# A change to a kernel

A Trainium2 kernel in raw Bass. Each change is traced through the code before it is run; then its result is given, and at the end why.

## The inputs

The reference program's inputs, by name, type and shape:

~~~text
L0_attn_u: float32 [8, 256, 256]
L0_attn_W_in: float32 [1160, 256]
L0_attn_conv_w: float32 [640, 4]
L0_attn_conv_b: float32 [640]
L0_attn_dt_bias: float32 [8]
L0_attn_A_log: float32 [8]
L0_attn_D_param: float32 [8]
L0_attn_norm_w: float32 [512]
L0_attn_W_out: float32 [256, 512]
L0_ffn_router_w: float32 [256, 8]
L0_ffn_gate_up_w: float32 [8, 256, 256]
L0_ffn_down_w: float32 [8, 128, 256]
L0_ffn_shared_gate_w: float32 [256, 128]
L0_ffn_shared_up_w: float32 [256, 128]
L0_ffn_shared_down_w: float32 [128, 256]
~~~

## The kernel

This version passes the check below. Parts that the changes do not touch are left out, as marked.

~~~python
from collections import namedtuple
from contextlib import ExitStack
import concourse.bass as bass
from concourse import mybir
F32 = mybir.dt.float32
F32R = mybir.dt.float32r
U32 = mybir.dt.uint32
ACT = mybir.ActivationFunctionType
ALU = mybir.AluOpType
P = 128
D = 256
KD = D // P
E = 8
I = 128
CG = 2 * I
H = 8
HD = 64
N = 64
DI = H * HD
KI = DI // P
TAPS = 4
SEQ = 256
G = 4
GT = G * P
NC = 5
EPS = 1e-5
ZC = D + H
# ... lines 28 to 34 stand in the diff
        return 5 + LATER.index(piece) % 2
    n = FIRST.index(piece)
    return 7 if n < 7 or n % 2 == 0 else 5
SH = -1
ORDER = [0, 1, 2, 3, 4, SH, 5, 6, 7]
NSTEP = len(ORDER)
AT_SH = ORDER.index(SH)
BEFORE = NSTEP - AT_SH
TURN, DOWN = 2, 4
def macaron_kernel(nc, u, wg_up, w_down, w_sh_gate, w_sh_up, w_sh_down, w_router, w_in_t, w_out_t,
                   conv_w, conv_b, dt_bias, a_log, d_param, norm_w, out):
    T = u.shape[0] // P
    NG = T // G
    LAST = BEFORE + NSTEP * T - 1
    EMPTY = [*range(1, BEFORE), BEFORE + NSTEP * (T - 1) + AT_SH]
    def real(q):
        return 0 <= q <= LAST and q not in EMPTY
    def count(q):
        if isinstance(q, int):
            return sum(real(k) for k in range(q + 1))
        return q + 2 - BEFORE
    u_v = u.rearrange("(t p) d -> p t d", p=P)
    out_v = out.rearrange("(t p) d -> p t d", p=P)
    with ExitStack() as ctx:
# ... lines 59 to 62 left out
        bank = [ctx.enter_context(nc.psum_tensor(f"bank{i}", [P, 512], F32)) for i in range(8)]
# ... lines 64 to 70 left out
        below = sb("below", [P, P])
        below_r = sb("below_r", [P, P], F32R)
        upto = sb("upto", [P, P])
        iota8 = sb("iota8", [P, E])
        half_neg = sb("half_neg", [P, G])
        cw, cb = sb("cw", [P, NC, TAPS]), sb("cb", [P, NC])
        nw = sb("nw", [P, KI])
        bias8, alog8, a8, d8 = sb("bias8", [P, H]), sb("alog8", [P, H]), sb("a8", [P, H]), sb("d8", [P, H])
# ... lines 79 to 82 left out
        M = sb("M", [P, 2, H, P])
        sil, hid = M[:, 0, 0:3, :], M[:, 0, 3:6, :]
# ... lines 85 to 97 left out
        zs = sb("zs", [P, 2, G, DI])
        COLS = CG + E
        SLOT = KD * COLS + D
        half = 2 * KI * GT // SLOT
        room = [xc[:].rearrange("p a b c -> p (a b c)"), zs[:].rearrange("p a b c -> p (a b c)")]
        slots = [room[i // half][:, (i % half) * SLOT:(i % half + 1) * SLOT] for i in range(2 * half)]
# ... lines 104 to 106 left out
        dtr = sb("dtr", [P, G, H])
        dtv, dtu, dtn = sb("dtv", [P, G, H]), sb("dtu", [P, G, H]), sb("dtn", [P, G, H])
        dtd, dts, dts2, dtq = sb("dtd", [P, G, H]), sb("dts", [P, G, H]), sb("dts2", [P, G, H]), sb("dtq", [P, G, H])
        dt = sb("dt", [P, 2, G, H])
        dA = sb("dA", [P, 2, G, H])
        dAh, dAl = sb("dAh", [P, 2, G, H], F32R), sb("dAl", [P, 2, G, H], F32R)
        rh, rl = sb("rh", [P, H, P], F32R), sb("rl", [P, H, P], F32R)
        edec = sb("edec", [P, 4, H])
        cbm = sb("cbm", [P, P])
# ... lines 116 to 123 left out
        x_in = [sem(f"x_in{i}") for i in range(NG)]
# ... lines 125 to 137 left out
        S = family("s", "stats var rstd xn nT nhi nlo conv acc tap xc z0 z0_out z1 zs dt dt_exp dA decay seg "
                   "misc xtok exp edec cbm M dec dtx xD btok dtxe y_mm carry state off off_mm y yoff yz sumsq vy ry yT yhi "
# ... lines 140 to 143 left out
        for e in range(1 + E):
            c0 = 0 if e == 0 else CG + E + (e - 1) * CG
            n = CG + E if e == 0 else CG
            chunks.append(("expert", e, c0, n))
        for c0 in range(0, NIN, COLS):
            chunks.append(("in", None, c0, min(COLS, NIN - c0)))
# ... lines 150 to 152 left out
        def load_chunk(sp, c):
            kind, e, c0, n = chunks[c]
# ... lines 155 to 172 left out
            elif kind == "in":
                sp.dma_start(raw1[r][:, :, 0:n], w_in_t.rearrange("(k p) f -> p k f", p=P)[:, :, c0:c0 + n]).then_inc(raw_in[r], 16)
            else:
                sp.dma_start(raw1[r][:, :, 0:D], w_out_t.rearrange("(k p) f -> p k f", p=P)[:, c0:c0 + KD, :]).then_inc(raw_in[r], 16)
# ... lines 177 to 187 left out
        def _(sp):
# ... lines 189 to 194 left out
            for i in range(1, NG):
# ... lines 196 to 203 left out
        def _(pool):
            pool.memset(ident[:], 0.0).then_inc(const_done, 1)
            pool.memset(upto[:], 0.0).then_inc(const_done, 1)
            pool.memset(below[:], 0.0).then_inc(const_done, 1)
# ... lines 208 to 211 left out
            pool.affine_select(out=upto[:], in_=upto[:], compare_op=ALU.is_gt, fill=1.0, base=0,
                               pattern=[[-1, P]], channel_multiplier=1).then_inc(const_done, 1)
            pool.affine_select(out=below[:], in_=below[:], compare_op=ALU.is_ge, fill=1.0, base=0,
# ... lines 215 to 228 left out
            def split_late(c):
                kind, _, c0, n = chunks[c]
                raw = raw1[c % NSLOT][:, :, 0:n]
                landed(pool, c)
                if kind == "in":
                    hi, lo = wih[:, :, c0:c0 + n], wil[:, :, c0:c0 + n]
                else:
                    hi, lo = woh[:, c0:c0 + KD, :], wol[:, c0:c0 + KD, :]
                    pool.wait_ge(par_in, 96)
                    for k in range(KD):
                        ins = pool.tensor_scalar(raw[:, k, :], raw[:, k, :], nw[:, c0 + k:c0 + k + 1], 0.0, ALU.mult,
                                                 ALU.add)
                    ins.then_inc(scaled, 1)
                    pool.wait_ge(scaled, c0 // KD + 1)
# ... lines 243 to 261 left out
            def decay(t):
                g, j = divmod(t, G)
                pool.wait_ge(S.dA, 2 * (g + 1))
                if t:
                    pool.wait_ge(S.seg, t)
                for r, a in ((rh, dAh), (rl, dAl)):
                    pool.tensor_tensor(r[:], upto[:].unsqueeze(1).broadcast_to([P, H, P]),
                                       as_f32(a[:, g % 2, j, :]).unsqueeze(2).broadcast_to([P, H, P]),
                                       ALU.mult).then_inc(S.decay, 1)
            def gate(t):
                g, j = divmod(t, G)
                pool.wait_ge(S.y, t + 1)
                if j == 0:
                    pool.wait_ge(S.zs, (G + 1) * (g + 1))
                if t % 2:
                    pool.wait_ge(S.off, t // 2 + 1)
                    pool.tensor_tensor(y, y, off, ALU.add).then_inc(S.yoff, 1)
                    pool.wait_ge(S.yoff, t // 2 + 1)
                if t >= 2:
                    pool.wait_ge(S.yT, t - 1)
                    pool.wait_ge(S.sumsq, t - 1)
                pool.tensor_tensor(yz[:, t % 2, :], y, zs[:, g % 2, j, :], ALU.mult).then_inc(S.yz, 1)
            def norm_root(t):
                pool.wait_ge(S.sumsq, t + 1)
                pool.tensor_scalar(vy[:, t % 2:t % 2 + 1], ss[:, t % 2:t % 2 + 1], 1.0 / DI, EPS,
                                   ALU.mult, ALU.add).then_inc(S.vy, 1)
                pool.wait_ge(S.vy, t + 1)
                if t >= 2:
                    pool.wait_ge(S.added, t - 1)
                pool.tensor_tensor(ry[:, t % 2:t % 2 + 1], vy[:, t % 2:t % 2 + 1], half_neg[:, 0:1],
                                   ALU.pow).then_inc(S.ry, 1)
            def scaled_inputs(t):
                pool.wait_ge(S.dtx, t + 1)
                pool.wait_ge(S.edec, t + 1)
                if t >= 2:
                    pool.wait_ge(S.carry, t // 2)
                pool.tensor_tensor(dtxe.rearrange("p (h d) -> p h d", h=H),
                                   dtx[:, t % 2, :].rearrange("p (h d) -> p h d", h=H),
                                   edec[:, t % 4, :].unsqueeze(2).broadcast_to([P, H, HD]),
                                   ALU.mult).then_inc(S.dtxe, 1)
            decay(0)
            decay(1)
            for t in range(T + 2):
                if t == T - 1:
                    for k in range(2):
# ... lines 307 to 318 stand in the diff
                for s in range(2):
                    root(FFN[1], 2 * i + s, s)
        @block.scalar
        def _(act):
            params = [(cw[:], conv_w), (cb[:], conv_b), (nw[:], norm_w),
                      (bias8[:], dt_bias.partition_broadcast(P)), (alog8[:], a_log.partition_broadcast(P)),
                      (d8[:], d_param.partition_broadcast(P))]
            for to, of in params:
                act.dma_start(to, of).then_inc(par_in, 16)
            def split_hi(e):
                landed(act, e)
                _, _, c0, n = chunks[e]
                act.activation(w1h[:, :, c0:c0 + n], raw1[e % NSLOT][:, :, 0:n], ACT.Copy).then_inc(w1_hi, 1)
            def x_hi(F, t, s):
                act.wait_ge(F.xT, t + 1)
                act.activation(xTh[:, s], bank[7][:, 0:D].rearrange("p (k n) -> p k n", k=KD),
                               ACT.Copy).then_inc(F.xhi, 1)
            def silu(F, q, r, t, s, e):
                act.wait_ge(F.gate_up, count(q))
                if not isinstance(q, int) or q >= 3:
                    act.wait_ge(F.hidden, count(q - 3))
                if e == SH:
# ... lines 341 to 386 left out
            def n_hi(g, pair):
                act.wait_ge(S.nT, 2 * g + pair + 1)
                if g:
                    act.wait_ge(S.conv, NC * g)
# ... lines 391 to 394 left out
            def conv_out(i):
                g, k = divmod(i, NC)
                c = CONV_ORDER[k]
                return xc[:, g % 2, c, :] if c < KI else bc[:]
            def conv_last(i):
                g, k = divmod(i, NC)
                c = CONV_ORDER[k]
                act.wait_ge(S.conv, i + 1)
                if g and c >= KI:
                    act.wait_ge(S.xc, NC * g)
                if g >= 2 and c < KI:
                    act.wait_ge(S.xtok, G * (g - 1))
                act.activation(conv_out(i), bank[piece_bank(g, f"c{k}")][:], ACT.Identity, scale=cw[:, c, TAPS - 1:TAPS],
                               bias=cb[:, c:c + 1]).then_inc(S.acc, 1)
            def conv_silu(i):
                g, k = divmod(i, NC)
                act.wait_ge(S.tap, (TAPS - 1) * (i + 1))
                if CONV_ORDER[k] < KI:
                    act.activation(conv_out(i), conv_out(i), ACT.Silu).then_inc(S.xc, 1)
                    return
                if g >= 2:
                    act.wait_ge(S.carry, G * (g - 1) // 2)
                    act.wait_ge(S.off_mm, G * (g - 1) // 2)
                    act.wait_ge(S.misc, G * (g - 1))
                act.activation(BT[:, g % 2, :], bc[0:N, :], ACT.Silu)
                act.activation(CT[:, g % 2, :], bc[N:P, :], ACT.Silu).then_inc(S.xc, 1)
            def z0_out(i):
                g, j = divmod(i, G)
                b = bank[piece_bank(g, f"z0{j}")]
                act.wait_ge(S.z0, i + 1)
                if j == 0 and g:
                    act.wait_ge(S.dt, DT_OPS * (g - 1) + 1)
                if j == 0 and g >= 2:
                    act.wait_ge(S.yz, G * (g - 1))
                act.activation(dtr[:, j, :], b[:, D:ZC], ACT.Copy)
                act.activation(zs[:, g % 2, j, 0:D], b[:, 0:D], ACT.Copy).then_inc(S.z0_out, 1)
            def z0_silu(g):
                act.wait_ge(S.z0_out, G * (g + 1))
                z = zs[:, g % 2, :, 0:D]
                act.activation(z, z, ACT.Silu).then_inc(S.zs, 1)
            def z1_silu(i):
                g, j = divmod(i, G)
                act.wait_ge(S.z1, i + 1)
                act.activation(zs[:, g % 2, j, D:DI], bank[piece_bank(g, f"z1{j}")][:, 0:D], ACT.Silu).then_inc(S.zs, 1)
            def dt_exp(g):
                act.wait_ge(S.dt, DT_OPS * g + 2)
                act.activation(dtu[:], dtn[:], ACT.Exp).then_inc(S.dt_exp, 1)
                if g == 0:
# ... lines 443 to 459 stand in the diff
            def square(t):
                act.wait_ge(S.yz, t + 1)
                if t >= 2:
                    act.wait_ge(S.vy, t - 1)
                if t:
                    act.wait_ge(S.sumsq, t)
                act.activation(sq, yz[:, t % 2, :], ACT.Square, accum_out=ss[:, t % 2:t % 2 + 1]).then_inc(S.sumsq, 1)
            def y_hi(t):
                act.wait_ge(S.yT, t + 1)
                if t:
                    act.wait_ge(S.o, t)
                act.activation(yTh[:], bank[turned_bank(t)][:].rearrange("p (k n) -> p k n", k=KI), ACT.Copy).then_inc(S.yhi, 1)
            def first_group(t, j):
                if t == T - 4 and j in (6, 8):
                    n_hi(0, (j - 6) // 2)
                if t in (T - 3, T - 2) and j in (6, 8):
                    z0_out(2 * (t - T + 3) + (j - 6) // 2)
                if t == T - 1 and j == 1:
                    dt_exp(0)
                if t == T - 1 and j in (2, 6):
                    conv_last((j - 2) // 4)
            def last_tile(t, j):
                if t == 0 and j == 0:
                    square(T - 1)
                if t == 0 and j == 3:
                    y_hi(T - 1)
            split_hi(0)
            x_hi(FFN[0], 0, 0)
            split_hi(1)
            first_step(FFN[0])
            ffn(FFN[0], first_group)
            conv_last(2)
# ... lines 492 to 501 stand in the diff
                g, j = divmod(t, G)
                more = g + 1 < NG
                c, z = NC * (g + 1), G * (g + 1)
                if t == T:
# ... lines 506 to 544 stand in the diff
        def _(dve):
            def split_lo(e):
                _, _, c0, n = chunks[e]
                dve.wait_ge(w1_hi, e + 1)
                dve.tensor_tensor(w1l[:, :, c0:c0 + n], raw1[e % NSLOT][:, :, 0:n], as_f32(w1h[:, :, c0:c0 + n]),
                                  ALU.subtract).then_inc(w1_lo, 1)
            def stats(F, t, s, ready):
                ready(t)
                dve.bn_stats(st6[:, s, :], x[:, bass.ds(t, 1), :].squeeze(1) if not isinstance(t, int) else x[:, t, :]).then_inc(F.stats, 1)
                dve.drain()
                dve.bn_aggr(mv[:, s, :], st6[:, s, :]).then_inc(F.stats, 1)
                dve.wait_ge(F.stats, 2 * t + 2)
                dve.tensor_scalar(ve[:, s:s + 1], mv[:, s, 1:2], EPS, None, ALU.add).then_inc(F.var, 1)
            def normal(F, t, s):
                dve.wait_ge(F.rstd, t + 1)
                if not isinstance(t, int) or t >= 2:
                    dve.wait_ge(F.xT, t - 1)
                src = x[:, bass.ds(t, 1), :].squeeze(1) if not isinstance(t, int) else x[:, t, :]
                dve.tensor_scalar(xn[:, s, :], src, mv[:, s, 0:1], rstd[:, s:s + 1], ALU.subtract,
                                  ALU.mult).then_inc(F.xn, 1)
            def x_lo(F, t, s):
                dve.wait_ge(F.xhi, t + 1)
# ... lines 567 to 646 left out
            dve.tensor_copy(below_r[:], below[:]).then_inc(const_done, 1)
            def first_ready(t):
# ... lines 649 to 652 left out
                if isinstance(t, int) and t == 2:
                    for i in range(1, NG):
                        dve.wait_ge(x_in[i], 16)
            def g_stats(g):
                for j in range(G):
                    dve.wait_ge(FFN[0].added, G * g + j + 1)
                    if g:
                        dve.wait_ge(S.xn, G * g)
                    dve.bn_stats(gst[:, j, :], x[:, G * g + j, :]).then_inc(S.stats, 1)
                for j in range(G):
                    dve.wait_ge(S.stats, 2 * G * g + G)
                    dve.bn_aggr(gmv[:, j, :], gst[:, j, :]).then_inc(S.stats, 1)
# ... lines 665 to 671 left out
            def n_lo(g, pair):
                dve.wait_ge(S.nhi, 2 * g + pair + 1)
                cols = slice(pair * 2 * P, (pair + 1) * 2 * P)
                dve.tensor_tensor(nTl[:, :, cols], bank[piece_bank(g, f"n{pair}")][:].rearrange("p (k n) -> p k n", k=KD),
                                  as_f32(nTh[:, :, cols]), ALU.subtract).then_inc(S.nlo, 1)
            def dt_steps(g, first, last):
                gp = g % 2
                a8_all = a8[:].unsqueeze(1).broadcast_to([P, G, H])
                for k in range(first, last):
                    if k and k <= DT_OPS:
                        dve.wait_ge(S.dt, DT_OPS * g + k)
                    if k == 0:
                        dve.wait_ge(S.z0_out, G * (g + 1))
                        dve.wait_ge(par_in, 96)
                        ins = dve.tensor_tensor(dtv[:], dtr[:], bias8[:].unsqueeze(1).broadcast_to([P, G, H]), ALU.add)
                    elif k == 1:
                        ins = dve.scalar_tensor_tensor(out=dtn[:], in0=dtv[:], scalar=-1.0, in1=dtv[:], op0=ALU.mult, op1=ALU.min)
                    elif k == 2:
                        dve.wait_ge(S.dt_exp, g + 1)
                        ins = dve.tensor_scalar(dtd[:], dtu[:], 2.0, None, ALU.add)
                    elif k == 3:
                        ins = dve.reciprocal(dtd[:], dtd[:])
                    elif k == 4:
                        ins = dve.tensor_tensor(dts[:], dtu[:], dtd[:], ALU.mult)
                    elif k == 5:
                        ins = dve.tensor_tensor(dts2[:], dts[:], dts[:], ALU.mult)
                    elif k == 6:
                        ins = dve.tensor_scalar(dtq[:], dts2[:], ATANH[0], None, ALU.mult)
                    elif k < 6 + len(ATANH):
                        ins = dve.scalar_tensor_tensor(out=dtq[:], in0=dtq[:], scalar=ATANH[k - 6], in1=dts2[:], op0=ALU.add,
                                                       op1=ALU.mult)
                    elif k == DT_OPS - 4:
                        ins = dve.scalar_tensor_tensor(out=dtq[:], in0=dtq[:], scalar=1.0, in1=dts[:], op0=ALU.add, op1=ALU.mult)
                    elif k == DT_OPS - 3:
                        ins = dve.tensor_scalar(dtv[:], dtv[:], 0.0, None, ALU.max)
                    elif k == DT_OPS - 2:
                        if g >= 2:
                            dve.wait_ge(S.misc, G * (g - 1))
                        ins = dve.scalar_tensor_tensor(out=dt[:, gp], in0=dtq[:], scalar=2.0, in1=dtv[:], op0=ALU.mult, op1=ALU.add)
                    elif k == DT_OPS - 1:
                        dve.wait_ge(a8_done, 1)
                        ins = dve.scalar_tensor_tensor(out=dA[:, gp], in0=dt[:, gp], scalar=-1.0, in1=a8_all, op0=ALU.mult,
                                                       op1=ALU.mult)
                    elif k == DT_OPS:
                        dve.tensor_copy(dAh[:, gp], dA[:, gp]).then_inc(S.dA, 1)
                        continue
                    else:
                        dve.wait_ge(S.dA, 2 * g + 1)
                        dve.tensor_tensor(dAl[:, gp], dA[:, gp], as_f32(dAh[:, gp]), ALU.subtract).then_inc(S.dA, 1)
                        continue
                    ins.then_inc(S.dt, 1)
            def tap(i, s):
                g, k = divmod(i, NC)
# ... lines 725 to 734 left out
            def conv(i):
                for s in range(1, TAPS):
                    tap(i, s)
            def heads(ap):
                return ap.rearrange("p (h d) -> p h d", h=H)
            def mix(t):
                g, j = divmod(t, G)
                dve.wait_ge(S.misc, t + 1)
                if t:
                    dve.wait_ge(S.M, 2 * t)
                dve.tensor_tensor(cbm[:], bank[3][:, 0:P], upto[:], ALU.mult).then_inc(S.cbm, 1)
                if t % 2 == 0:
                    if t:
                        dve.wait_ge(S.carry, t // 2)
                    dve.tensor_copy(Btok[:], bank[3][:, 256:256 + N]).then_inc(S.btok, 1)
                dve.wait_ge(S.cbm, t + 1)
                if t >= 2:
                    dve.wait_ge(S.y_mm, t - 1)
                for half in range(2):
                    dve.wait_ge(S.exp, 2 * t + half + 1)
                    hs = slice(4 * half, 4 * half + 4)
                    dve.tensor_tensor(M[:, t % 2, hs, :], M[:, t % 2, hs, :], cbm[:].unsqueeze(1).broadcast_to([P, 4, P]),
                                      ALU.mult).then_inc(S.M, 1)
# ... lines 758 to 760 left out
                dve.tensor_tensor(heads(dtx[:, t % 2, :]), heads(bank[2][:]),
                                  dt[:, g % 2, j, :].unsqueeze(2).broadcast_to([P, H, HD]), ALU.mult).then_inc(S.dtx, 1)
                if t >= 2:
                    dve.wait_ge(S.y, t - 1)
                dve.tensor_tensor(heads(xD[:, t % 2, :]), heads(bank[2][:]),
                                  d8[:].unsqueeze(2).broadcast_to([P, H, HD]), ALU.mult).then_inc(S.xD, 1)
            def sum_y(t):
                dve.wait_ge(S.y_mm, t + 1)
                dve.wait_ge(S.xD, t + 1)
                if t:
                    dve.wait_ge(S.yz, t)
                dve.tensor_tensor(y, bank[4][:], xD[:, t % 2, :], ALU.add).then_inc(S.y, 1)
                if t % 2:
                    dve.wait_ge(S.off_mm, t // 2 + 1)
                    dve.tensor_tensor(heads(off), heads(bank[7][:]), edec[:, t % 4, :].unsqueeze(2).broadcast_to([P, H, HD]),
                                      ALU.mult).then_inc(S.off, 1)
# ... lines 777 to 785 left out
            def first_group(t, j):
                if t == T - 4 and j == 0:
                    g_stats(0)
                if t == T - 4 and j == 4:
                    g_normal(0)
                if (t, j) in ((T - 4, 7), (T - 3, 0)):
                    n_lo(0, t - T + 4)
                if t == T - 3 and j == 4:
                    g_stats(1)
                if t == T - 3 and j == 7:
                    g_normal(1)
                if t == T - 1 and j == 0:
                    dt_steps(0, 0, 2)
                if t == T - 1 and 2 <= j < 5:
                    dt_steps(0, 2 + 6 * (j - 2), min(2 + 6 * (j - 1), DT_OPS + 2))
# ... lines 801 to 803 left out
                dve.wait_ge(S.added, t + 1)
            def last_tile(t, j):
                if t == 0 and j == 3:
                    y_lo(T - 1)
                if t == 0 and j == 6:
                    add_ssd(T - 1)
            stats(FFN[0], 0, 0, first_ready)
            split_lo(0)
            normal(FFN[0], 0, 0)
            stats(FFN[0], 1, 1, first_ready)
            x_lo(FFN[0], 0, 0)
            split_lo(1)
            hidden(FFN[0], 0, 0, 0, SH)
            split_lo(2)
            route(FFN[0], 0, 0)
            h_lo(FFN[0], 0, 0)
            shares(FFN[0], 0, 0)
            ffn(FFN[0], first_ready, first_group)
            for k in range(2, NC):
                conv(k)
            for t in range(T + 1):
# ... lines 825 to 855 stand in the diff
                if t == T:
                    hidden(FFN[1], 0, 0, 0, SH)
                    route(FFN[1], 0, 0)
                if t >= 2:
# ... lines 860 to 871 stand in the diff
            shares(FFN[1], 0, 0)
            ffn(FFN[1], second_ready, last_tile)
        @block.tensor
        def _(pe):
            def product(out_ap, lhs, rhs, first=True, last=True):
                pe.matmul(out_ap, lhs[0], rhs[0], start=first, stop=False)
                pe.matmul(out_ap, lhs[0], rhs[1], start=False, stop=False)
                return pe.matmul(out_ap, lhs[1], rhs[0], start=False, stop=last)
            def x_turn(F, t, s):
                pe.wait_ge(F.xn, t + 1)
                if not isinstance(t, int) or t >= 1:
                    pe.wait_ge(F.xlo, t)
                for k in range(KD):
                    ins = pe.transpose(bank[7][:, k * P:(k + 1) * P], xn[:, s, k * P:(k + 1) * P], ident[:])
                ins.then_inc(F.xT, 1)
            def gate_up(F, q, r, t, s, e):
                if not isinstance(q, int) or q >= 3:
                    pe.wait_ge(F.hidden, count(q - 3))
                pe.wait_ge(F.xlo, t + 1)
                if F is FFN[0] and isinstance(t, int) and t == 0:
                    pe.wait_ge(w1_lo, e + 2)
                c0, n = (0, CG + E) if e == SH else (CG + E + e * CG, CG)
                for k in range(KD):
                    ins = product(bank[1 + r % 3][:, 0:n], (xTh[:, s, k, :], xTl[:, s, k, :]),
                                  (w1h[:, k, c0:c0 + n], w1l[:, k, c0:c0 + n]), k == 0, k == KD - 1)
# ... lines 897 to 912 left out
            def ffn(F, beside):
                def tile(t, s):
                    q0 = t * NSTEP + BEFORE
                    last = isinstance(t, int) and t == T - 1
                    for j, e in enumerate(ORDER):
                        q, r = q0 + j, s * NSTEP + BEFORE + j
                        if j == 2 and not last:
                            if F is FFN[0] and isinstance(t, int) and t in (T - 3, T - 2):
                                pe.wait_ge(*[(S.nlo, 2), (S.z0_out, 2)][t - T + 3])
# ... lines 922 to 958 left out
            def reuse(b, sem_, value):
                if b in last_read:
                    pe.wait_ge(*last_read[b])
                last_read[b] = (sem_, value)
            def n_turn(g, pairs=(0, 1)):
                for pair in pairs:
                    b = piece_bank(g, f"n{pair}")
                    reuse(b, S.nlo, 2 * g + pair + 1)
                    pe.wait_ge(S.xn, G * g + 2 * pair + 2)
                    for k in range(KD):
                        for v in range(2):
                            c = k * 2 * P + v * P
                            ins = pe.transpose(bank[b][:, c:c + P], gxn[:, 2 * pair + v, k * P:(k + 1) * P], ident[:])
                    ins.then_inc(S.nT, 1)
            def conv_mm(i):
                g, k_ = divmod(i, NC)
                c0 = DI + H + CONV_ORDER[k_] * P
                pe.wait_ge(S.nlo, 2 * g + 2)
                b = piece_bank(g, f"c{k_}")
                reuse(b, S.tap, (TAPS - 1) * (i + 1))
                for k in range(KD):
                    ins = product(bank[b][:], (wih[:, k, c0:c0 + P], wil[:, k, c0:c0 + P]),
                                  (nTh[:, k, :], nTl[:, k, :]), k == 0, k == KD - 1)
                ins.then_inc(S.conv, 1)
            def z_mm(i, half):
                g, j = divmod(i, G)
# ... lines 985 to 991 stand in the diff
                                  k == 0, k == KD - 1)
# ... lines 993 to 1004 stand in the diff
                    hs = slice(4 * half, 4 * half + 4)
# ... lines 1006 to 1011 stand in the diff
                if j == 0:
                    pe.wait_ge(S.xc, NC * (g + 1))
                reuse(2, S.xD, t + 1)
# ... lines 1015 to 1021 stand in the diff
            def y_turn(t):
                pe.wait_ge(S.yz, t + 1)
                reuse(turned_bank(t), S.ylo, t + 1)
                for c in range(KI):
                    ins = pe.transpose(bank[turned_bank(t)][:, c * P:(c + 1) * P], yz[:, t % 2, c * P:(c + 1) * P], ident[:])
                ins.then_inc(S.yT, 1)
            def y_sum(t):
                g, j = divmod(t, G)
                pe.wait_ge(S.M, 2 * (t + 1))
                pe.wait_ge(S.dtx, t + 1)
                reuse(4, S.y, t + 1)
                for h in range(H):
                    ins = pe.matmul(bank[4][:, h * HD:(h + 1) * HD], M[:, t % 2, h, :], dtx[:, t % 2, h * HD:(h + 1) * HD],
                                    start=True, stop=True)
                ins.then_inc(S.y_mm, 1)
                if t % 2 == 0:
                    pe.wait_ge(S.dtxe, t // 2 + 1)
                    pe.wait_ge(S.btok, t // 2 + 1)
                    reuse(7, S.state, t // 2 + 1)
                    pe.matmul(bank[7][0:N, :], Btok[:], dtxe, start=True, stop=True).then_inc(S.carry, 1)
                else:
                    pe.wait_ge(S.state, t // 2 + 1)
                    reuse(7, S.off, t // 2 + 1)
                    pe.matmul(bank[7][:], CT[:, g % 2, j * P:(j + 1) * P], state[:], start=True, stop=True).then_inc(S.off_mm, 1)
            def o_mm(t):
                pe.wait_ge(S.ylo, t + 1)
                b = out_bank(t)
                reuse(b, S.added, t + 1)
# ... lines 1050 to 1052 left out
            def first_group(t, j):
# ... lines 1054 to 1060 left out
                if t in (T - 3, T - 2) and j in (5, 7):
                    pe.wait_ge(FFN[0].xlo, t + 2)
                    z_mm(2 * (t - T + 3) + (j - 5) // 2, 0)
                if t == T - 1 and j == 1:
                    conv_mm(0)
                if t == T - 1 and j == 5:
                    conv_mm(1)
                if t == T - 1 and j == 8:
                    conv_mm(2)
            def last_tile(t, j):
                if t == 0 and j == 2:
                    y_turn(T - 1)
                if t == 0 and j == 4:
                    o_mm(T - 1)
            pe.wait_ge(const_done, 8)
            x_turn(FFN[0], 0, 0)
            gate_up(FFN[0], 0, 0, 0, 0, SH)
            h_turn(FFN[0], 0, 0)
            ffn(FFN[0], first_group)
            segments(0)
            for k in range(3, NC):
                conv_mm(k)
            for j in range(G):
                z_mm(j, 1)
            for t in range(T + 1):
# ... lines 1086 to 1128 stand in the diff
                reuse(b, None, None)
            ffn(FFN[1], last_tile)
def kernel(L0_attn_u, L0_attn_W_in, L0_attn_conv_w, L0_attn_conv_b, L0_attn_dt_bias, L0_attn_A_log,
           L0_attn_D_param, L0_attn_norm_w, L0_attn_W_out, L0_ffn_router_w, L0_ffn_gate_up_w, L0_ffn_down_w,
           L0_ffn_shared_gate_w, L0_ffn_shared_up_w, L0_ffn_shared_down_w):
    import numpy as np
    import concourse.bacc as bacc
    from concourse.bass_utils import run_bass_kernel_spmd
    u = np.asarray(L0_attn_u)
    w_in = np.asarray(L0_attn_W_in)
    half = DI // 2
    arrays = {
        "u": u.reshape(-1, D),
        "wg_up": L0_ffn_gate_up_w,
        "w_down": L0_ffn_down_w,
        "w_sh_gate": L0_ffn_shared_gate_w,
        "w_sh_up": L0_ffn_shared_up_w,
        "w_sh_down": L0_ffn_shared_down_w,
        "w_router": L0_ffn_router_w,
        "w_in_t": np.concatenate([w_in[:half], w_in[-H:], w_in[half:-H]], axis=0).T,
        "w_out_t": np.asarray(L0_attn_W_out).T,
        "conv_w": np.asarray(L0_attn_conv_w).reshape(NC, P, TAPS).transpose(1, 0, 2),
        "conv_b": np.asarray(L0_attn_conv_b).reshape(NC, P).T,
# ... lines 1152 to 1166 left out
~~~

## The check

Each version is built for the chip and then run in the instruction-level simulator with its race detector on. The run must end, and the outputs must be finite and agree with the reference within bounds. A version can fail by a data race, a semaphore race, a deadlock, NaN or inf, wrong values, a read of memory that it has not written, or a refusal by the build. The simulator fills memory that was never written with NaN and refuses most reads of bytes that still belong to an earlier tile. The race detector takes semaphore waits and drains, with what follows from them, as order. Queue order serves between TensorE's matmuls and transposes, except in the row-tile case below; on another engine it does not order a compute instruction's write after an earlier compute instruction's read, whatever the distance. It also counts as data races, when nothing orders them, two engines on one PSUM bank and 32-partition quadrant, reads included; two matmuls from different row tiles of one tiling mode into one bank and quadrant; and two Pool instructions in which different Q7 cores both read or both write the same 16 partitions, the cores being counted from each operand's start partition. A wait on an engine's compute instruction covers its earlier compute instructions. Most reads of SBUF or PSUM bytes last written under another tensor's name are refused, padding included.

## Change 1, to the kernel above

~~~diff
--- before.py
+++ after.py
@@ -28,7 +28,7 @@
 CONV_ORDER = [4, 0, 1, 2, 3]
 DT_OPS = 17
 FIRST = ["n0", "n1", "z00", "z01", "z02", "z03", "c0", "c1", "c2", "c3", "c4", "z10", "z11", "z12", "z13"]
-LATER = ["n0", "n1", "z00", "z01", "c0", "z02", "z03", "c1", "c2", "c3", "c4", "z10", "z11", "z12", "z13"]
+LATER = ["n0", "n1", "c0", "z00", "z01", "z02", "z03", "c1", "c2", "c3", "c4", "z10", "z11", "z12", "z13"]
 ATANH = [1.0 / k for k in (15, 13, 11, 9, 7, 5, 3)]
 def piece_bank(g, piece):
     if g:
@@ -307,12 +307,12 @@
                         root(FFN[1], k, k)
                 if t >= 2:
                     norm_root(t - 2)
+                if 1 <= t <= T:
+                    gate(t - 1)
                 if t < T and t % 2 == 0:
                     scaled_inputs(t)
                 if t % G == 1 and t // G + 2 < NG:
                     group_root(t // G + 2)
-                if 1 <= t <= T:
-                    gate(t - 1)
                 if t + 2 < T:
                     decay(t + 2)
             with pool.Fori(1, T // 2) as i:
@@ -443,17 +443,17 @@
                     act.wait_ge(par_in, 16 * len(params))
                     act.activation(a8[:], alog8[:], ACT.Exp).then_inc(a8_done, 1)
             def decays(t):
+                act.wait_ge(S.seg, t + 1)
+                if t >= 2:
+                    act.wait_ge(S.y_mm, t - 1)
+                for half in range(2):
+                    act.activation(M[:, t % 2, half * 4:half * 4 + 4, :], bank[half][:].rearrange("p (h n) -> p h n", h=4),
+                                   ACT.Exp).then_inc(S.exp, 1)
                 act.wait_ge(S.dec, t + 1)
                 if t >= 4:
                     act.wait_ge(S.dtxe, t // 2 - 1)
                     act.wait_ge(S.off, t // 2 - 1)
-                act.activation(edec[:, t % 4, :], bank[3][:, P:P + H], ACT.Exp).then_inc(S.edec, 1)
-                act.wait_ge(S.seg, t + 1)
-                if t >= 2:
-                    act.wait_ge(S.y_mm, t - 1)
-                for half in range(2):
-                    act.activation(M[:, t % 2, half * 4:half * 4 + 4, :], bank[half][:].rearrange("p (h n) -> p h n", h=4),
-                                   ACT.Exp).then_inc(S.exp, 1)
+                act.activation(edec[:, t % 4, :], bank[4][:, 0:H], ACT.Exp).then_inc(S.edec, 1)
             def carried(t):
                 act.wait_ge(S.carry, t // 2 + 1)
                 act.activation(state[:], bank[7][0:N, :], ACT.Copy).then_inc(S.state, 1)
@@ -492,10 +492,10 @@
             decays(0)
             for k in range(3, NC):
                 conv_last(k)
-            z0_silu(0)
             conv_silu(0)
             for j in range(G):
                 z1_silu(j)
+            z0_silu(0)
             for k in range(1, NC):
                 conv_silu(k)
             for t in range(T + 1):
@@ -506,39 +506,44 @@
                     x_hi(FFN[1], 0, 0)
                 if t >= 2:
                     square(t - 2)
+                if t % 2 and t <= T:
+                    carried(t - 1)
                 if more and j == 0:
                     n_hi(g + 1, 0)
                     n_hi(g + 1, 1)
-                if more and j == 1:
-                    z0_out(z + 2)
-                    z0_out(z + 3)
-                    dt_exp(g + 1)
-                if more and j == 2:
-                    conv_last(c + 2)
-                if more and j == 3:
-                    z0_silu(g + 1)
-                    for k in range(NC - 1):
-                        conv_silu(c + k)
-                    z1_silu(z)
-                if t >= 2:
-                    y_hi(t - 2)
-                if more and j == 3:
-                    conv_silu(c + 4)
-                    z1_silu(z + 1)
-                if t % 2 and t <= T:
-                    carried(t - 1)
-                if more and j == 0:
-                    z0_out(z)
-                    z0_out(z + 1)
-                if more and j in (1, 2):
-                    conv_last(c + [1, 3][j - 1])
-                if more and j == 3:
-                    z1_silu(z + 2)
-                    z1_silu(z + 3)
                 if t + 1 < T:
                     decays(t + 1)
-                if more and j in (0, 2):
-                    conv_last(c + [0, 4][j // 2])
+                if more:
+                    if j == 1:
+                        z0_out(z + 1)
+                    if j == 2:
+                        conv_last(c + 3)
+                    if j == 3:
+                        conv_silu(c)
+                        z1_silu(z)
+                if t >= 2:
+                    y_hi(t - 2)
+                if more:
+                    if j == 0:
+                        conv_last(c)
+                        z0_out(z)
+                    if j == 1:
+                        z0_out(z + 2)
+                        z0_out(z + 3)
+                        dt_exp(g + 1)
+                        conv_last(c + 1)
+                        conv_last(c + 2)
+                    if j == 2:
+                        conv_last(c + 4)
+                    if j == 3:
+                        conv_silu(c + 1)
+                        z1_silu(z + 1)
+                        conv_silu(c + 2)
+                        z1_silu(z + 2)
+                        conv_silu(c + 3)
+                        z1_silu(z + 3)
+                        conv_silu(c + 4)
+                        z0_silu(g + 1)
             first_step(FFN[1])
             ffn(FFN[1], last_tile)
         @block.vector
@@ -825,31 +830,37 @@
                 g, j = divmod(t, G)
                 more = g + 1 < NG
                 c = NC * (g + 1)
-                if more and j == 3:
-                    conv(c + 4)
+                if t and j == 0:
+                    sum_y(t - 1)
+                if more and j == 0:
+                    n_lo(g + 1, 0)
+                    n_lo(g + 1, 1)
                 if t < T:
                     mix(t)
                 else:
                     x_lo(FFN[1], 0, 0)
+                if t and j:
+                    sum_y(t - 1)
                 if t == T - 1:
                     stats(FFN[1], 0, 0, second_ready)
                     stats(FFN[1], 1, 1, second_ready)
-                if more and j == 0:
-                    n_lo(g + 1, 0)
-                    n_lo(g + 1, 1)
-                if more and j == 1:
-                    dt_steps(g + 1, 0, 2)
                 if more and j == 2:
                     conv(c + 2)
+                if more and j == 3:
+                    conv(c + 4)
                 if t >= 2:
                     y_lo(t - 2)
-                if 1 <= t <= T:
-                    sum_y(t - 1)
+                if more and j == 0:
+                    if g + 2 < NG:
+                        g_stats(g + 2)
+                    conv(c)
                 if more and j == 1:
-                    dt_steps(g + 1, 2, 6)
+                    dt_steps(g + 1, 0, 6)
                     for k in range(1, TAPS):
                         tap(c + 1, k)
                         dt_steps(g + 1, 3 + 3 * k, 6 + 3 * k)
+                if more and j == 2:
+                    conv(c + 3)
                 if t == T - 1:
                     dve.wait_ge(S.carry, T // 2)
                     normal(FFN[1], 0, 0)
@@ -860,12 +871,6 @@
                     add_ssd(t - 2)
                 if more and j == 1:
                     dt_steps(g + 1, 15, DT_OPS + 2)
-                if g + 2 < NG and j == 0:
-                    g_stats(g + 2)
-                if more and j == 0:
-                    conv(c)
-                if more and j == 2:
-                    conv(c + 3)
                 if g + 2 < NG and j == 3:
                     g_normal(g + 2)
             h_lo(FFN[1], 0, 0)
@@ -985,7 +990,7 @@
                 pe.wait_ge(S.nlo, 2 * g + 2)
                 cols = slice(j * P, (j + 1) * P)
                 b, w = piece_bank(g, f"z{half}{j}"), [slice(0, ZC), slice(ZC, ZC + D)][half]
-                reuse(b, *[(S.z0_out, i + 1), (S.zs, (G + 1) * g + j + 2)][half])
+                reuse(b, *[(S.z0_out, i + 1), (S.zs, (G + 1) * g + j + 1)][half])
                 for k in range(KD):
                     lhs = (nTh[:, k, cols], nTl[:, k, cols])
                     ins = product(bank[b][:, 0:ZC if half == 0 else D], lhs, (wih[:, k, w], wil[:, k, w]),
@@ -993,12 +998,6 @@
                 ins.then_inc([S.z0, S.z1][half], 1)
             def segments(t):
                 g, j = divmod(t, G)
-                pe.wait_ge(S.dA, 2 * (g + 1))
-                if t:
-                    pe.wait_ge(S.btok, (t + 1) // 2)
-                reuse(3, S.cbm, t + 1)
-                pe.matmul(bank[3][:, P:P + H], below[:] if t % 2 == 0 else upto[:], dA[:, g % 2, j, :], start=True,
-                          stop=True).then_inc(S.dec, 1)
                 pe.wait_ge(S.decay, 2 * (t + 1))
                 for half in range(2):
                     reuse(half, S.exp, 2 * t + half + 1)
@@ -1006,6 +1005,9 @@
                     pe.matmul(bank[half][:], below_r[:], rh[:, hs, :].rearrange("p h n -> p (h n)"), start=True, stop=False)
                     ins = pe.matmul(bank[half][:], below_r[:], rl[:, hs, :].rearrange("p h n -> p (h n)"), start=False, stop=True)
                 ins.then_inc(S.seg, 1)
+                reuse(4, S.edec, t + 1)
+                pe.matmul(bank[4][:, 0:H], below[:] if t % 2 == 0 else upto[:], dA[:, g % 2, j, :], start=True,
+                          stop=True).then_inc(S.dec, 1)
             def chunk_in(t):
                 g, j = divmod(t, G)
                 cols = slice(j * P, (j + 1) * P)
@@ -1015,7 +1017,9 @@
                 for c in range(KI):
                     ins = pe.transpose(bank[2][:, c * P:(c + 1) * P], xc[:, g % 2, c, cols], ident[:])
                 ins.then_inc(S.xtok, 1)
-                pe.wait_ge(S.edec, t + 1)
+                if t:
+                    pe.wait_ge(S.btok, (t + 1) // 2)
+                reuse(3, S.cbm, t + 1)
                 if t % 2 == 0:
                     pe.transpose(bank[3][:, 256:256 + N], BT[:, g % 2, cols], ident[0:N, 0:N])
                 pe.matmul(bank[3][:, 0:P], BT[:, g % 2, cols], CT[:, g % 2, cols], start=True, stop=True).then_inc(S.misc, 1)
@@ -1086,43 +1090,52 @@
                 g, j = divmod(t, G)
                 more = g + 1 < NG
                 c, z = NC * (g + 1), G * (g + 1)
-                if t < T:
+                if t < T and j:
                     chunk_in(t)
-                else:
+                if t == T:
                     reuse(7, FFN[1].xlo, 1)
                     x_turn(FFN[1], 0, 0)
+                if t:
+                    y_sum(t - 1)
                 if more and j == 0:
                     n_turn(g + 1)
-                if more and j == 1:
-                    z_mm(z + 2, 0)
-                    z_mm(z + 3, 0)
-                if more and j == 2:
-                    conv_mm(c + 2)
-                if more and j == 3:
-                    z_mm(z, 1)
-                if t >= 2:
-                    y_turn(t - 2)
-                if more and j == 3:
-                    z_mm(z + 1, 1)
-                if 1 <= t <= T:
-                    y_sum(t - 1)
-                if more and j == 0:
-                    z_mm(z, 0)
-                    z_mm(z + 1, 0)
-                if more and j in (1, 2):
-                    conv_mm(c + [1, 3][j - 1])
-                if more and j == 3:
-                    z_mm(z + 2, 1)
-                    z_mm(z + 3, 1)
+                if t < T and j == 0:
+                    chunk_in(t)
                 if t + 1 < T:
                     segments(t + 1)
+                if more:
+                    if j == 1:
+                        z_mm(z + 1, 0)
+                    if j == 2:
+                        conv_mm(c + 3)
+                    if j == 3:
+                        z_mm(z, 1)
+                if t >= 2:
+                    y_turn(t - 2)
+                if more:
+                    if j == 0:
+                        conv_mm(c)
+                    if j == 1:
+                        z_mm(z + 2, 0)
+                        z_mm(z + 3, 0)
+                        conv_mm(c + 1)
+                    if j == 2:
+                        conv_mm(c + 4)
+                    if j == 3:
+                        z_mm(z + 1, 1)
                 if t == T:
                     reuse(1, FFN[1].hidden, 1)
                     gate_up(FFN[1], 0, 0, 0, 0, SH)
                 if t >= 2:
                     o_mm(t - 2)
-                if more and j in (0, 2):
-                    conv_mm(c + [0, 4][j // 2])
+                if more:
+                    if j == 0:
+                        z_mm(z, 0)
+                    if j == 1:
+                        conv_mm(c + 2)
+                    if j == 3:
+                        z_mm(z + 2, 1)
+                        z_mm(z + 3, 1)
             reuse(4, FFN[1].hlo, 1)
             h_turn(FFN[1], 0, 0)
             for b in (0, 2, 3, 5):
~~~

### Trace

1. Hunks in diff order.
- `LATER`: `c0` moves ahead of `z00`, which changes the bank 5/6 parity of the pieces c0, z00 and z01.
- Pool: `gate(t - 1)` now comes before `scaled_inputs(t)` (y, yz, dtxe).
- `decays`: the two M exponentials come first; edec is then read from `bank[4][:, 0:H]` instead of bank 3.
- ACT prologue: `z0_silu(0)` goes after the z1_silu calls (S.zs order).
- ACT loop: `carried` is earlier and the conv/z pieces are spread differently.
- DVE loop: `sum_y(t-1)` goes before `mix` when j == 0 and right after it otherwise; n_lo, taps, g_stats and dt_steps move.
- `z_mm`: the S.zs value becomes j + 1.
- `segments`: the dec matmul goes to bank 4, after seg; the waits on S.dA and S.btok go.
- `chunk_in`: the S.edec wait goes; waits on S.btok and bank 3's last reader arrive.
- PE loop: `y_sum(t-1)` is earlier, `chunk_in` is later when j == 0, and the pieces are spread again.

2. Banks of the later pieces, `5 + LATER.index(piece) % 2`: n0 5, n1 6, c0 5, z00 6, z01 5, z02 6, z03 5, c1 6, c2 5, c3 6, c4 5, z10 6, z11 5, z12 6, z13 5. The PE issues n0, n1, c0, z00 at j=0; z01, z02, z03, c1, c2 at j=1; c3, c4 at j=2; z10 to z13 at j=3. That is the list's order, and each use goes through `reuse`. Does each reader run in time? z01 in bank 5 waits for c0's taps; DVE runs `conv(c)` at j=0 and ACT runs `conv_last(c)` at j=0. Both are ahead of the need. The bodies of turned_bank and out_bank are left out.

3. Does the zs count agree? Group 0 on ACT runs four z1_silu and then z0_silu, so z1 piece j is increment j+1. Later groups run z1_silu(z) to z1_silu(z+3) and z0_silu last, giving 5g+j+1. `gate` waits for 5(g+1), which is all five. This closes with `(G + 1) * g + j + 1`.

4. Is dA ready for the dec matmul without the S.dA wait? segments still has `pe.wait_ge(S.decay, 2 * (t + 1))`, and Pool's decay waits `S.dA, 2 * (g + 1)`. The DVE instructions behind it come after dA's write. For the overwrite at g=2, dt_steps waits S.misc 4. chunk_in(3) follows segments(3) on the PE, so that wait covers the dec reads. No gap here.

5. Bank 4 has three users. Middle trip t=5: y_sum(4) waits S.edec >= 6 (set by segments(5)), then records (S.y, 5). segments(6) waits S.y >= 5 before its dec matmul and records (S.edec, 7). y_sum(5) at t=6 waits that. ACT and DVE reads therefore never meet a PE write. The bank × quadrant collision that the Trainium skill's PSUM page warns of is kept off by these waits. For segments(0), bank 4's earlier user is the FFN; its lines are left out, so nothing is held against it.

6. Is edec ordered before DVE's off multiply, now that chunk_in no longer waits S.edec? For odd t, y_sum(t-1) waits S.edec >= t+1, and off_mm(t) is later on the PE; DVE waits off_mm. For t=T-1, y_sum(T-2) waits S.edec >= T. Covered. The slot overwrite at t=4 waits dtxe 1 and off 1, which are the readers of tiles 0 and 1.

7. Bank 3 in chunk_in(t): S.btok >= (t+1)//2 counts the even tiles before t (t=1: 1, t=2: 1, t=3: 2), and `reuse(3, S.cbm, t + 1)` waits for cbm t. Both DVE reads of the previous tile are finished.

8. Pool: scaled_inputs(t) behind gate(t-1). At t=2, gate(1) needs S.y 2 and S.off 1. Those come from DVE's sum_y(1), after y_sum(1) on the PE. y_sum(1) needs state 1, from carried(0) in ACT's t=1 trip. dtxe for tile 2 is needed only by y_sum(2) at t=3. No cycle in that trip.

9. A boundary with j=0 inside the loop, t=4. PE: y_sum(3), n_turn(2), chunk_in(4), segments(5). DVE: sum_y(3), n_lo, mix(4). y_sum(3) needs only mix(3)'s M and dtx, state 2 and bank 7's last reader. sum_y(3) then gets y_mm 4 and off_mm 2. This trip runs where more is true; where it is false, the same without n_turn and n_lo.

10. The last trip, t=T. T is a whole number of groups, as `NG = T // G` and the group loops require, so `divmod(T, 4)` gives j=0. PE does, in order:
`reuse(7, FFN[1].xlo, 1)`, then `x_turn(FFN[1], 0, 0)`, then `y_sum(t - 1)`.
The first records `last_read[7] = (FFN[1].xlo, 1)`. y_sum(T-1) has an odd tile: it issues y_mm T, waits S.state T/2, then calls `reuse(7, S.off, t // 2 + 1)`, which waits FFN[1].xlo >= 1 before the matmul that increments S.off_mm to T/2.

11. Who raises FFN[1].xlo to 1? On DVE it is `x_lo(FFN[1], 0, 0)`, in the else branch of `if t < T: mix(t)`. The new line ahead of it, `if t and j == 0: sum_y(t - 1)`, is true at t=T. Does sum_y(T-1) finish without the PE's off matmul? Its first part does, with y_mm T. Then T-1 is odd, and `dve.wait_ge(S.off_mm, t // 2 + 1)` asks for T/2. Only the matmul held in step 10 gives that increment.

12. Could an earlier DVE line have supplied xlo? At t=T-1 DVE runs stats and `normal(FFN[1], 0, 0)`, which give xn and not xlo. ACT's x_hi(FFN[1], 0, 0) at t=T supplies xhi, for which x_lo waits, and does nothing for off_mm. In the old order x_lo came ahead of sum_y at t=T, so the PE's wait was met. Now the PE waits for xlo, DVE stands at off_mm before x_lo, and the cycle is closed on every schedule.

13. Weighing: bank 4 sharing, edec, dA, zs and bank 3 counts hold in the printed lines; no race was found ahead of t=T. The PE–DVE cycle at the last trip, bank 7's xlo against off_mm, does not depend on timing. The forecast is a hang there.

Verdict before the run: it deadlocks (chance of passing: 4 in 100).

### Result

The version deadlocked.

~~~text
DeadlockException: Deadlock detected!
simulate(): machine quiescent with 15 timeline(s) still parked — deadlock:
  Core 0: DVE waits for PE, PE waits for DVE.
  The program has branches, so an instruction said to be still to come may never run.
  Core 0: DVE is stuck at I-3759 (TensorTensor, kernel.py:780): s_off_mm (Sem196) is 7 and must be >= 8. PE I-6941 (Matmult, kernel.py:1049) would add 1, but PE is stuck at it.
  Core 0: PE is stuck at I-6941 (Matmult, kernel.py:1049): f1_xlo (Sem148) is 0 and must be >= 1. DVE I-3761 (TensorTensor, kernel.py:572) would add 1, but comes 1 instruction after I-3759, where DVE is stuck; 7 more instructions would add to it.
  Core 0: ACT is stuck at I-1635 (EventSemaphore, just before kernel.py:4
~~~

## Trying a fix

Steps 10 to 12 found this: at t=T, PE I-6941 waits `f1_xlo` (0, needs 1), while DVE I-3759, in `sum_y(T-1)`, waits `s_off_mm` (7, needs 8) ahead of `x_lo`. Restoring DVE's order there answers PE's `x_turn` order. The ACT line is cut.

~~~diff
--- before.py
+++ after.py
@@ -831,5 +831,5 @@
                 more = g + 1 < NG
                 c = NC * (g + 1)
-                if t and j == 0:
+                if 0 < t < T and j == 0:
                     sum_y(t - 1)
                 if more and j == 0:
@@ -840,5 +840,5 @@
                 else:
                     x_lo(FFN[1], 0, 0)
-                if t and j:
+                if t and (j or t == T):
                     sum_y(t - 1)
                 if t == T - 1:
~~~

At t=T, `x_lo` now needs only PE's `x_turn` and ACT's `x_hi`, both ahead of their later work. It raises xlo, PE issues off_mm, and `sum_y(T-1)` follows. Every tile is still summed once, and earlier trips keep the change's order. The off read still precedes `hidden`. The remaining risk is a fault in the last trip or the second FFN, which the hang may have hidden. Chance of passing: 87 in 100.

The patched version passed the check.

The patched version passed, so the run confirms that `x_lo` ahead of `sum_y(T-1)` cures the hang and that it hid no second fault from the check; it was not run on a chip. Only the early sum in the last trip is given up. `y_sum` ahead of `x_turn` on the PE would be another place, in place of this patch and not on top of it, since `x_turn` would then wait for the off read, which the patch puts behind `x_lo`; it was not run.

## Why change 1 failed

The rule comes from the code and the message: each queue waits in program order, and neither increment has another source in time. Before the change, DVE ran `x_lo` ahead of `sum_y(t - 1)` at t = T, so bank 7's recorded reader finished first.

A chip would hang too (not run): the Trainium skill's page "Debugging Trainium Hangs" lists an unsatisfiable set of semaphore waits as a cause.

The trace in hindsight. The forecast was right. Steps 10 to 12 decide it, naming both waits and the blocked x_lo.

Step 1 is false in naming c0 among the pieces whose bank parity changes: c0 goes from index 4 to index 2 of `LATER` and stays in bank 5; only z00 and z01 change banks.

Step 8 is false in "needed only by y_sum(2)": `act.wait_ge(S.dtxe, t // 2 - 1)` asks for 2 in decays(6) and decays(7), so they need tile 2's increment as well.

Step 9 omits a wait when it says that y_sum(3) "needs only" mix(3)'s M and dtx, state 2 and bank 7's last reader: `reuse(4, S.y, t + 1)` in y_sum(3) also waits for S.edec 5, recorded by segments(4). None of these slips changes the finding.

Step 9's last reader of bank 7 also rests on the left-out `turned_bank` and `out_bank`. The patched version passes with the rest unchanged, which settles for the check the doubts on these banks and on bank 4's FFN user.

To carry over. When a call moves ahead of a branch inside a pipelined loop, run the drain trip by hand. There j returned to 0 and the branch held another instruction, so check whether the moved call waits for a peer engine that itself waits, for bank reuse or for anything else, for the instruction now left behind.
